# A change to a kernel

A Trainium2 kernel in raw Bass. Each change is traced through the code before it is run; then its result is given, and at the end why.

## The inputs

From the reference program:

~~~python
kernel_name = 'mk_xattn_seq_d4_seqx_r8_2d69d7'
~~~

The reference program's inputs, by name, type and shape:

~~~text
x: float32 [4, 512, 128]
ctx_1024: float32 [4, 154, 128]
itok_BxS2_4_31999: int32 [4, 154]
ctxb_2048x64: float32 [4, 154, 64]
L0_xattn_A: float32 [64, 64]
L0_xattn_Bmat: float32 [128, 64]
L0_xattn_Cmat: float32 [64, 128]
L0_xattn_W_in: float32 [128, 128]
L0_xattn_b_in: float32 [128]
L0_xattn_W_qkv: float32 [384, 128]
L0_xattn_b_qkv: float32 [384]
L0_xattn_W_o: float32 [128, 128]
L0_xattn_b_o: float32 [128]
L0_xattn_W_prog: float32 [128, 64]
L0_xattn_b_prog: float32 [128]
L0_xattn_g1: float32 [128]
L0_xattn_beta1: float32 [128]
L0_xattn_g2: float32 [128]
L0_xattn_beta2: float32 [128]
L1_xattn_W_qkv: float32 [384, 128]
L1_xattn_b_qkv: float32 [384]
L1_xattn_W_o: float32 [128, 128]
L1_xattn_b_o: float32 [128]
L1_xattn_ln_gamma: float32 [128]
L1_xattn_ln_beta: float32 [128]
L2_xattn_ln1_g: float32 [128]
L2_xattn_ln1_b: float32 [128]
L2_xattn_w_qkv: float32 [384, 128]
L2_xattn_w_prj1: float32 [128, 128]
L2_xattn_b_prj1: float32 [128]
L2_xattn_ln2_g: float32 [128]
L2_xattn_ln2_b: float32 [128]
L2_xattn_w_q: float32 [128, 128]
L2_xattn_w_kv: float32 [256, 128]
L2_xattn_w_prj2: float32 [128, 128]
L2_xattn_b_prj2: float32 [128]
L2_xattn_ln3_g: float32 [128]
L2_xattn_ln3_b: float32 [128]
L2_xattn_w_fc1: float32 [512, 128]
L2_xattn_b_fc1: float32 [512]
L2_xattn_w_fc2: float32 [128, 512]
L2_xattn_b_fc2: float32 [128]
L3_xattn_ln_g: float32 [128]
L3_xattn_ln_b: float32 [128]
L3_xattn_wq: float32 [128, 1024]
L3_xattn_bq: float32 [1024]
L3_xattn_wkv: float32 [128, 2048]
L3_xattn_bkv: float32 [2048]
L3_xattn_wo: float32 [1024, 128]
L3_xattn_bo: float32 [128]
~~~

## The kernel

This version passes the check below. Parts that the changes do not touch are left out, as marked.

~~~python
from contextlib import ExitStack
import numpy as np
import concourse.bass as bass
from concourse import mybir
F32 = mybir.dt.float32
BF16 = mybir.dt.bfloat16
ACT = mybir.ActivationFunctionType
ALU = mybir.AluOpType
AXX = mybir.AxisListType.X
B, T, D = 4, 512, 128
KV, KP = 154, 160
KL = KV - 128
C = 128
NCH = T // C
TOK = B * C
S = 64
HID = 512
EPS = 1e-5
HS3 = 64
E3 = 1024
BIG = -1.0e38
QPART = (0, 0, 0, 1, 1, 2)
KPART = (0, 1, 2, 0, 1, 0)
NCOMBO = len(QPART)
class Layer:
    def __init__(self, name, heads, hd, own_keys=False, causal=False):
        self.name, self.heads, self.hd = name, heads, hd
        self.own_keys, self.causal = own_keys, causal
        self.packs = heads // 4
        self.wide = hd == HS3
        self.per_tile = 1 if hd == 16 else 2
    def leftover(self, c):
        return not self.own_keys and not (self.causal and c == 0)
    def units(self, c):
        out = [("left", 0, 0)] if self.leftover(c) else []
        blocks = range(c + 1) if self.own_keys else range(1)
        return out + [("full", p, k) for p in range(self.packs) for k in blocks]
# ... lines 38 to 41 left out
    def keys(self, c):
        if self.own_keys:
            return (c + 1) * C
        return KV if self.leftover(c) else C
# ... lines 46 to 53 left out
L0 = Layer("L0", 8, 16)
L1 = Layer("L1", 16, 8)
L2S = Layer("L2S", 16, 8, own_keys=True, causal=True)
L2X = Layer("L2X", 16, 8)
L3 = Layer("L3", 16, HS3, causal=True)
ORDER = [L0, L1, L2S, L2X, L3]
# ... lines 60 to 76 left out
    at, out = 0, {}
# ... lines 78 to 83 left out
        self.kind, self.args = kind, args
        self.g0, self.g1, self.mx, self.u, self.f, self.l, self.o = g0, g1, mx, u, f, l, o
        self.nm, self.sp, self.ld, self.ln, self.xd, self.fi, self.op = nm, sp, ld, ln, xd, fi, op
def make_plan():
    count = dict.fromkeys("g0 g1 mx u f l o nm sp ld ln xd fi op".split(), 0)
# ... lines 89 to 163 stand in the diff
        last_block = k == (c if layer.own_keys else 0)
# ... lines 165 to 243 stand in the diff
    ctx = ExitStack()
    def sb(name, shape, dt=F32):
        return ctx.enter_context(nc.sbuf_tensor(name, shape, dt))
    def sem(name):
        return ctx.enter_context(nc.semaphore(name))
    with ctx:
# ... lines 250 to 254 left out
        def P(name):
            for (at, _), t in zip(places, par):
                if name in at:
                    o, n = at[name]
                    return t[:, o:o + n]
            raise KeyError(name)
# ... lines 261 to 263 left out
        X = sb("residual", [128, NCH, B, D])
        Z = sb("normed", [128, B, D])
        XT = sb("normedT", [128, TOK])
        QF = sb("projected", [128, B * KP])
        SPL = sb("parts", [128, 3, B * KP], BF16)
        QS = sb("query_stack", [128, 2, 8, TOK], BF16)
# ... lines 270 to 279 stand in the diff
        early_at, n_early = columns(EARLY)
        EA = ARENA[:, 3 * T * B:3 * T * B + n_early]
        def early(name):
            o, n = early_at[name]
            return EA[:, o:o + n].rearrange("p (b n) -> p b n", b=B)
        VW = sb("values", [128, B * 16 * 16 + B * 4 * 128])
# ... lines 286 to 289 left out
        VAR = sb("values_arena", [128, B * 16 * 65])
        V0 = VAR[:, 0:B * 8 * 32].rearrange("p (b h n) -> p b h n", b=B, h=8)
        V0L = VAR[:, B * 8 * 32:2 * B * 8 * 32].rearrange("p (b k n) -> p b k n", b=B, k=2)
        VS = VAR[:, 0:B * NCH * 256].rearrange("p (b c h n) -> p b c h n", b=B, c=NCH, h=16)
        V3 = VAR[:, 0:B * 16 * 65].rearrange("p (b h n) -> p b h n", b=B, h=16)
        ZC = sb("normed_ctx", [128, B, KP])
        CT0, CT3 = VAR[:, 2 * B * 256:2 * B * 256 + B * KP].rearrange("p (b n) -> p b n", b=B), ZC
# ... lines 297 to 301 left out
        NMX = sb("negmax", [128, 2, 16])
        NMR = sb("negmax_rest", [128, 16])
        NM3 = sb("negmax_parts", [128, 2, 128], BF16)
        NMT = sb("negmaxT", [128, 2, 128], BF16)
        REC = sb("reciprocals", [128, 16])
        ST = sb("stats", [128, B, 6])
        MV = sb("mean_var", [128, B, 2])
        RS = sb("rstd", [128, 3, B])
        PM = sb("probs_sum", [128, B])
        SB = sb("scaled_bias", [128, 16])
        parts_dram = nc.dram_tensor("parts_dram", [3, 128, B * KP], BF16).ap()
        banks = [ctx.enter_context(nc.psum_tensor(f"bank{i}", [128, 512], F32)) for i in range(8)]
        MB, SBK, OB, G0, G1 = banks[0:2], banks[2:4], banks[4:6], banks[6], banks[7]
        early_in, consts_in, x_in = sem("early_loaded"), sem("consts_loaded"), sem("x_loaded")
        par_in = [sem(f"params_loaded{i}") for i in range(3)]
        stored, stacked, out_done = sem("parts_stored"), sem("stack_loaded"), sem("output_stored")
        g0_full, g0_free = sem("g0_full"), sem("g0_free")
        g1_full, g1_free = sem("g1_full"), sem("g1_free")
        mx_full, mx_free = sem("max_scores_full"), sem("max_scores_free")
        nm_ready = sem("negmax_ready")
        s_full, p_ready, pv_done, o_free = sem("scores_full"), sem("probs_ready"), sem("probs_used"), sem("attended_free")
        dve_step, pool_step = sem("dve_step"), sem("pool_step")
        var_ready, rstd_ready, z_ready = sem("var_ready"), sem("rstd_ready"), sem("z_ready")
        split_ready, operand_ready, fills, x_done = sem("split_ready"), sem("operand_ready"), sem("fills"), sem("x_done")
        bias_ready = sem("scaled_bias_ready")
        au_ready, silu_ready, y_ready, states_ready = sem("au_ready"), sem("silu_ready"), sem("y_ready"), sem("states_ready")
        def wait(eng, s, n):
            if n > 0:
                eng.wait_ge(s, n)
# ... lines 331 to 348 left out
        def _(sp):
            sp.dma_start(EA[:, :], early_dram[:, :]).then_inc(early_in, 16)
            sp.dma_start(shared[:, 0:places[0][1]], params_dram[0][:, :]).then_inc(par_in[0], 16)
            sp.dma_start(par[1][:, :], params_dram[1][:, :]).then_inc(par_in[1], 16)
            sp.dma_start(con[:, :], consts_dram[:, :]).then_inc(consts_in, 16)
            for c in range(NCH):
# ... lines 355 to 368 stand in the diff
                        wait(sp, pv_done, last_use(layer))
                    for k in range(NCOMBO):
                        part = parts_dram[(QPART if what == "q" else KPART)[k], :, 0:n]
# ... lines 372 to 394 left out
        def _(pool):
            steps = [0]
            def link(ins):
                steps[0] += 1
                ins.then_inc(pool_step, 1)
                pool.wait_ge(pool_step, steps[0])
            def put(out, value):
                link(nc.gpsimd.memset(out, value))
            def last_put(out, value, n):
                nc.gpsimd.memset(out, value).then_inc(fills, 1)
                pool.wait_ge(fills, n)
            def ones_left(t, at, width, stride):
# ... lines 407 to 413 stand in the diff
                        put(QS[:, :, :, :].rearrange("p a g n -> p (a g n)").bitcast(F32), 0.0)
                        put(KAW[:, :], 0.0)
# ... lines 416 to 419 left out
                    elif name == "layer 1":
# ... lines 421 to 424 left out
                        for ones in ones_left(VAL, 8, 8, 32):
                            put(ones, 1.0)
# ... lines 427 to 448 stand in the diff
                        pool.wait_ge(fills, 1)
                    pool.wait_ge(var_ready, st.ln + 1)
                    nc.gpsimd.tensor_tensor(RS[0:p, 1, :], RS[0:p, 0, :], RS[0:p, 2, :], ALU.pow).then_inc(rstd_ready, 1)
        @block.tensor
        def _(pe):
            def mm(out, lhsT, rhs, start=True, stop=True):
                return nc.tensor.matmul(out, lhsT, rhs, start=start, stop=stop, skip_group_check=True)
# ... lines 456 to 461 left out
            for st in plan:
# ... lines 463 to 486 left out
                elif k == "own_values":
                    pe.wait_ge(g0_free, st.g0)
                    for b in range(B):
# ... lines 490 to 500 stand in the diff
                    parameters(f"{layer.name}wk")
                    src = operand(layer).rearrange("p b n -> p (b n)")
                    for half in range(2):
                        wait(pe, g1_free, st.g1 + half)
                        mm(G1[:, 0:2 * KP], P(f"{layer.name}wk"), src[:, half * 2 * KP:(half + 1) * 2 * KP]).then_inc(g1_full, 1)
# ... lines 506 to 519 stand in the diff
                        ins = mm(G0[:, b * D:(b + 1) * D], src[:, b, 0:128], w)
                    ins.then_inc(g0_full, 1)
                    pe.wait_ge(g0_free, st.g0 + 1)
                    n = layer.packs * layer.hd
                    for j in range(4):
                        wj = w.rearrange("p (k j d) -> p k j d", j=4, d=layer.hd)[:, :, j, :]
                        for b in range(B):
# ... lines 527 to 553 stand in the diff
                        o = (h - h0) * n
                        q = q_op(layer, i, h, b)
# ... lines 556 to 564 left out
                elif k == "negmaxT":
                    layer, b = st.args
                    pe.wait_ge(nm_ready, st.nm)
# ... lines 568 to 577 stand in the diff
                        for p in range(layer.packs):
                            out = bank[:, p * C:(p + 1) * C]
# ... lines 580 to 586 left out
                    else:
                        for j in range(4):
# ... lines 589 to 592 left out
                            if layer.masked_block(c) == kb:
                                mm(out, K("identb"), K("maskT"), start=False, stop=False)
# ... lines 595 to 607 stand in the diff
                    if layer.own_keys:
# ... lines 609 to 682 left out
                elif k == "mlp2":
                    c = st.args[0]
                    pe.wait_ge(g1_free, st.g1)
# ... lines 686 to 697 stand in the diff
                                                  CTX3[:, (4 * half + t) * 128:(4 * half + t + 1) * 128], P("ident"))
                    ins.then_inc(g0_full, 1)
# ... lines 700 to 706 left out
        def _(act):
            def affine_copy(out, in_, bias=None, scale=1.0):
                if bias is None:
                    return nc.scalar.activation(out, in_, ACT.Copy, scale=scale)
                return nc.scalar.activation(out, in_, ACT.Identity, bias=bias, scale=scale)
            act.wait_ge(par_in[0], 16)
            act.wait_ge(par_in[1], 16)
            for st in plan:
                k = st.kind
                if k == "project":
# ... lines 717 to 724 left out
                    elif layer is L1:
                        act.wait_ge(bias_ready, 1)
                        bias = SB[:, 1:2]
# ... lines 728 to 739 stand in the diff
                    wait(act, g0_full, st.g0)
                    for half in range(2):
                        act.wait_ge(g1_full, st.g1 + half + 1)
# ... lines 743 to 763 stand in the diff
                        w = layer.packs * C
# ... lines 765 to 785 left out
                elif k == "scan":
                    for t in range(1, T):
                        c, col = divmod(t - 1, C)
                        act.wait_ge(y_ready, t)
                        nc.scalar.activation(ZT[0:S, t, :], MB[c % 2][0:S, col * B:(col + 1) * B], ACT.Silu)\
# ... lines 791 to 801 stand in the diff
            steps = [0]
            def link(ins):
                steps[0] += 1
                ins.then_inc(dve_step, 1)
                dve.wait_ge(dve_step, steps[0])
            def over_batches(row):
                return row.unsqueeze(1).broadcast_to([128, B, D])
# ... lines 809 to 821 left out
            for st in plan:
                k = st.kind
                if k == "ln":
                    what, c = st.args
                    p = 32 if what == "ctxl" else 128
                    src = X[:, c, :, :] if what == "x" else early(what)
# ... lines 828 to 833 stand in the diff
                    for b in range(B):
# ... lines 835 to 840 stand in the diff
                        ins = nc.vector.tensor_scalar(Z[0:p, b, :], src[0:p, b, :], MV[0:p, b, 0:1], RS[0:p, 1, b:b + 1],
# ... lines 842 to 858 left out
                elif k == "turn":
# ... lines 860 to 864 left out
                    else:
                        g, be = {L0: ("L0g1", "L0be1"), "u": ("L0g2", "L0be2"), L2S: ("L2g1", "L2b1"),
# ... lines 867 to 888 stand in the diff
                        .then_inc(g0_free, 1)
                    dve.wait_ge(g0_full, st.g0 + 2)
                    for j in range(4):
                        r = slice(32 * j, 32 * j + KL)
                        ins = nc.vector.tensor_copy(vl[r, :, :, 32 * j:32 * j + hd],
# ... lines 894 to 916 stand in the diff
                    nc.vector.tensor_reduce(NMX[:, b % 2, h0:h0 + n_h],
# ... lines 918 to 924 stand in the diff
                    split3([NM3[:, b % 2, 16 * s:16 * s + n] for s in range(3)], NMX[:, b % 2, 0:n], NMR[:, 0:n])\
                        .then_inc(nm_ready, 1)
                elif k == "attended1":
# ... lines 928 to 932 left out
                    nc.vector.tensor_tensor(CTK[:, b % 2, :].rearrange("p (h n) -> p h n", n=hd), w[:, :, 0:hd],
                                            REC[:, 0:n].unsqueeze(2).broadcast_to([128, n, hd]), ALU.mult).then_inc(g0_free, 1)
                elif k in ("back", "state_out", "mlp2"):
# ... lines 936 to 947 stand in the diff
                    link(nc.vector.tensor_tensor(X[:, c, :, :], Z[:, :, :], over_batches(P("L1g")), ALU.mult))
                    nc.vector.tensor_tensor(X[:, c, :, :], X[:, c, :, :], over_batches(P("L1b")), ALU.add).then_inc(x_done, 1)
# ... lines 950 to 960 left out
                                                ALU.add).then_inc(states_ready, 1)
# ... lines 962 to 968 stand in the diff
                    rec = REC[:, 4 * p:4 * p + 4]
                    link(nc.vector.reciprocal(rec, w[:, :, HS3]))
# ... lines 971 to 977 stand in the diff
                                            ALU.add).then_inc(g0_free, 1)
# ... lines 979 to 997 left out
    ctx = a["ctx_1024"]
# ... lines 999 to 1038 left out
        for n, cols in names:
# ... lines 1040 to 1047 left out
        for part in range(3):
            maxsel[16 * part + h, h] = 1
            leftsel[16 * part + h, h // 4, h % 4] = 1
    later = (r[None, :] > q[:, None])
    left = (r[:, None] % 32 > q[None, :])
# ... lines 1053 to 1064 left out
~~~

## The check

Each version is built for the chip and then run in the instruction-level simulator with its race detector on. The run must end, and the outputs must be finite and agree with the reference within bounds. A version can fail by a data race, a semaphore race, a deadlock, NaN or inf, wrong values, a read of memory that it has not written, or a refusal by the build. The simulator fills memory that was never written with NaN and refuses most reads of bytes that still belong to an earlier tile.

## Change 1, to the kernel above

~~~diff
--- before.py
+++ after.py
@@ -89,75 +89,89 @@
     plan = []
     ended = {}
     closed = [0]
+    needs = {}
+    fill_no = {}
+    todo, urgent = [], []
     def add(kind, *args, **events):
         plan.append(Step(kind, args, **count))
         for k, n in events.items():
             count[k] += n
-    def split(layer, what, i):
-        add("split", layer, what, i, sp=1, ld=layer.per_tile * NCOMBO)
-    def front(layer, i, c):
-        def norm():
-            if layer is not L1:
-                add("ln", "x", c, ln=1)
-        def project():
-            add("turn", layer, c, g0=1)
-            if layer is L3:
-                add("project3", c, g1=8)
-                return
-            add("project", layer, "q", g1=1)
-            split(layer, "q", i)
-            if layer.own_keys:
-                add("project", layer, "k", g1=1)
-                split(layer, "k", i)
-                add("own_values", c, g0=1)
-        return norm, project
-    def key_prep(layer):
-        if layer in (L0, L3):
-            add("operand", layer, op=1)
-        if layer is L3:
-            add("keys3", g1=16)
-        else:
+    def later(kind, *args, **events):
+        return lambda: add(kind, *args, **events)
+    def split(layer, what, i, fill):
+        add("split", layer, what, i, fill_no[fill], sp=1, ld=layer.per_tile * NCOMBO)
+    def norm(what, c):
+        return [later("ln", what, c), later("norm", what, c, ln=1)]
+    def project(layer, what, i, fill):
+        add("project", layer, what, g1=1)
+        split(layer, what, i, fill)
+        needs["stack", i] = count["ld"]
+    def own_values(i, c):
+        add("own_values", c, fill_no["own keys"], g0=1)
+        needs["values", i] = count["g0"]
+    def front(i):
+        layer, c = instances[i]
+        out = [] if layer is L1 else norm("x", c)
+        out.append(later("turn", layer, c, g0=1))
+        if layer is not L3:
+            out.append(lambda: project(layer, "q", i, "start"))
+        if layer.own_keys:
+            out += [lambda: project(layer, "k", i, "own keys"), lambda: own_values(i, c)]
+        return out
+    def project3(c, b):
+        def half(h):
+            add("project3", c, b, h, g1=1)
+            needs["queries", c, b] = count["g1"]
+        return [lambda: half(0), lambda: half(1)]
+    def key_prep(layer, fill):
+        def keys():
             add("keys", layer, g1=2)
-            split(layer, "k", 0)
-    def value_prep(layer):
-        add("values3" if layer is L3 else "values", layer, g0=12 if layer is L3 else 2)
-    def attention(layer, i, c, hooks):
+            split(layer, "k", 0, fill)
+            needs["keys", layer.name] = count["ld"]
+        return [keys]
+    def value_prep(layer, fill):
+        def values():
+            add("values", layer, fill_no[fill], g0=2)
+            needs["values", layer.name] = count["g0"]
+        return [values]
+    def keys3(t):
+        add("keys3", t, fill_no["layer 3"], g1=2)
+        needs["keys", L3.name] = count["g1"]
+    def values3(b, part):
+        add("values3", b, part, fill_no["layer 3"], g0=1)
+        needs["values", L3.name] = count["g0"]
+    def fill(name, pieces=1):
+        def piece(k):
+            add("fill", name, k, pieces, fi=int(k == pieces - 1))
+            fill_no[name] = count["fi"]
+        return [lambda k=k: piece(k) for k in range(pieces)]
+    def mlp(c):
+        return norm("x", c) + [later("turn", "mlp", c, g0=1), later("mlp1", c, g1=4), later("mlp2", c, g0=1, xd=1)]
+    def back(layer, c):
+        out = [later("back", layer, c, g0=1, xd=1)]
+        if layer is L0:
+            out += norm("x", c) + [later("turn", "u", c, g0=1), later("u1", g1=1), later("u2", c, g0=1)]
+        if layer is L1:
+            out += norm("x", c) + [later("affine", c, xd=1)]
+        if layer is L2X:
+            out += mlp(c)
+        return out
+    def maxima(batch, at, n):
+        i, layer, c, b = batch
         n_banks = len(layer.max_banks(c))
-        units = layer.units(c)
-        def maxima(b, at, n):
-            lo, hi = n_banks * at // n, n_banks * (at + 1) // n
-            for m in range(lo, hi):
-                add("max", layer, i, c, b, m, mx=1)
-        maxima(0, 0, 1)
-        add("negmax", layer, i, 0, nm=1)
-        add("negmaxT", layer, 0, g1=1)
-        held = None
-        for b in range(B):
-            for k, unit in enumerate(units):
-                full = unit[0] == "full"
-                add("score", layer, i, c, b, unit, u=1, f=int(full), l=int(not full))
-                scored = plan[-1]
-                if held is not None:
-                    attend(layer, c, *held)
-                if b + 1 < B:
-                    maxima(b + 1, k, len(units))
-                if not layer.wide:
-                    if b and k == 1:
-                        add("attended1", layer, b - 1, closed[0], g0=1)
-                    if b and k == 2:
-                        add("attended2", layer, b - 1, g1=1)
-                held = (b, unit, scored)
-            if b + 1 < B:
-                add("negmax", layer, i, b + 1, nm=1)
-                add("negmaxT", layer, b + 1, g1=1)
-            for hook in hooks.get(b, []):
-                hook()
-        attend(layer, c, *held)
-        ended[i] = count["f"]
-        if not layer.wide:
-            add("attended1", layer, B - 1, closed[0], g0=1)
-            add("attended2", layer, B - 1, g1=1)
-    def attend(layer, c, b, unit, scored):
+        for m in range(n_banks * at // n, n_banks * (at + 1) // n):
+            if layer.wide:
+                loads, g1 = 0, max(needs["queries", c, b], needs["keys", L3.name])
+            else:
+                loads, g1 = max(needs["stack", i], 0 if layer.own_keys else needs["keys", layer.name]), 0
+            add("max", layer, i, c, b, m, loads, g1, mx=1)
+    def negmax(batch):
+        add("negmax", batch[1], batch[3], nm=1)
+    def negmaxT(batch):
+        add("negmaxT", batch[1], batch[3], g1=1)
+        needs["negmax"] = count["g1"]
+    def attend(batch, unit, scored):
+        i, layer, c, b = batch
         if unit[0] == "left":
             return
         _, p, k = unit
@@ -165,79 +179,123 @@
         last_pack = p == layer.packs - 1
         closes = last_block and (layer.wide or last_pack)
         opens = k == 0 and (layer.wide or p == 0)
-        add("attend", layer, c, b, p, k, scored, opens, last_block, o=int(closes))
+        values = needs["values", i if layer.own_keys else layer.name]
+        add("attend", layer, c, b, p, k, scored, opens, last_block, values, o=int(closes))
         if closes:
             closed[0] = scored.f + 1
         if layer.wide:
             add("weigh3", c, b, p, closed[0])
+            if p % 2:
+                urgent.append(later("turn3", b, p // 2, count["o"], g0=1))
             if last_pack:
-                for half in range(2):
-                    add("turn3", b, half, g0=1)
-                add("out3", c, b, g0=1, xd=1)
-    def fill(name):
-        add("fill", name, fi=1)
-    fill("start")
-    add("ln", "ctx", 0, ln=1)
-    add("ctx_turn", 0, g0=1)
-    add("ln", "ctxl", 0, ln=1)
-    add("ctx_turn", 1, g0=1)
-    key_prep(L0)
-    value_prep(L0)
-    def state_input(c):
-        add("ln", "x", c, ln=1)
-        add("turn", "u", c, g0=1)
-        add("u1", g1=1)
-        add("u2", c, g0=1)
+                urgent.append(later("out3", c, b, g0=1, xd=1))
+    def run(first, end, tasks):
+        batches = [(i, *instances[i], b) for i in range(first, end) for b in range(B)]
+        maxima(batches[0], 0, 1)
+        negmax(batches[0])
+        negmaxT(batches[0])
+        held = before = None
+        for n, batch in enumerate(batches):
+            i, layer, c, b = batch
+            following = batches[n + 1] if n + 1 < len(batches) else None
+            todo.extend(tasks(i, b))
+            units = layer.units(c)
+            n_units = len(units)
+            spread = max(1, n_units - 2)
+            turned = needs["negmax"]
+            for k, unit in enumerate(units):
+                turn_now = following and k == n_units - 1
+                if turn_now and n_units > 3:
+                    negmaxT(following)
+                add("score", layer, i, c, b, unit, turned, u=1, f=int(unit[0] == "full"), l=int(unit[0] == "left"))
+                scored = plan[-1]
+                if turn_now and n_units <= 3:
+                    negmaxT(following)
+                if held is not None:
+                    attend(*held)
+                held = (batch, unit, scored)
+                if following and k < spread:
+                    maxima(following, k, spread)
+                    if k == spread - 1:
+                        negmax(following)
+                if urgent:
+                    urgent.pop(0)()
+                if before and not before[1].wide:
+                    if k == 1:
+                        add("attended1", before[1], before[3], closed[0], g0=1)
+                    if k == 2:
+                        add("attended2", before[1], before[3], g1=1)
+                        if before[3] == B - 1:
+                            first, *rest = back(before[1], before[2])
+                            urgent.append(first)
+                            todo.extend(rest)
+                slots = (B - b) * n_units - k
+                for _ in range(min(len(todo), max(1, -(-len(todo) // slots))) if b or k else 0):
+                    todo.pop(0)()
+            if b == B - 1:
+                ended[i] = count["f"]
+            before = batch
+        attend(*held)
+        i, layer, c, b = before
+        if layer.wide:
+            while urgent:
+                urgent.pop(0)()
+        else:
+            add("attended1", layer, b, closed[0], g0=1)
+            add("attended2", layer, b, g1=1)
+            todo.extend(back(layer, c))
+    def flush():
+        while todo:
+            todo.pop(0)()
     instances = [(layer, c) for layer in ORDER for c in range(NCH)]
-    fronts = [front(layer, i, c) for i, (layer, c) in enumerate(instances)]
-    fronts[0][0]()
-    fronts[0][1]()
-    for i, (layer, c) in enumerate(instances):
-        hooks = {}
-        ahead = i + 1 < len(instances) and not (layer is L0 and c == NCH - 1) \
-            and not (layer is L2X and c == NCH - 1) and layer is not L3
-        if ahead:
-            hooks[0] = [fronts[i + 1][0]]
-            hooks[1] = [fronts[i + 1][1]]
+    at = {layer.name: NCH * n for n, layer in enumerate(ORDER)}
+    todo += fill("start")
+    for n, what in enumerate(("ctx", "ctxl")):
+        todo += norm(what, 0) + [later("ctx_turn", n, g0=1)]
+    todo.append(later("operand", L0, op=1))
+    todo += key_prep(L0, "start") + front(0) + value_prep(L0, "start")
+    flush()
+    def tasks0(i, b):
+        return front(i + 1) if b == 0 and i + 1 < NCH else []
+    run(0, NCH, tasks0)
+    todo += fill("layer 1") + key_prep(L1, "layer 1") + value_prep(L1, "layer 1")
+    flush()
+    add("scan")
+    for k in range(NCH):
+        add("state_out", k, g0=1, xd=1)
+    todo += front(at["L1"])
+    flush()
+    steps3 = [lambda t=t: keys3(t) for t in range(8)] + \
+        [lambda b=b, part=part: values3(b, part) for b in range(B) for part in range(3)]
+    def tasks1(i, b):
+        layer, c = instances[i]
+        if i + 1 == at["L3"]:
+            return front(i + 1) if b == B - 1 else steps3[(c - 1)::NCH - 1] if b == 0 else []
+        if b > 0:
+            return []
+        out = front(i + 1)
         if layer is L1 and c == 0:
-            hooks[3] = [lambda: fill("own keys")]
-            hooks[2] = [lambda: add("late_params")]
+            out += [later("late_params")] + fill("own keys", 6)
         if layer is L2S and c == 1:
-            hooks[2] = [lambda: key_prep(L2X)]
-            hooks[3] = [lambda: value_prep(L2X)]
+            out += key_prep(L2X, "layer 1") + value_prep(L2X, "layer 1")
         if layer is L2X and c == 0:
-            hooks[2] = [lambda: fill("layer 3")]
-            hooks[3] = [lambda: key_prep(L3)]
-        attention(layer, i, c, hooks)
-        if layer is not L3:
-            add("back", layer, c, g0=1, xd=int(layer is not L1))
-        if layer is L1:
-            add("ln", "x", c, ln=1)
-            add("affine", c, xd=1)
-        if layer is L0:
-            state_input(c)
-        if layer is L0 and c == NCH - 1:
-            fill("layer 1")
-            key_prep(L1)
-            value_prep(L1)
-            add("scan")
-            for k in range(NCH):
-                add("state_out", k, g0=1, xd=1)
-            fronts[i + 1][0]()
-            fronts[i + 1][1]()
-        if layer is L2X and c == NCH - 1:
-            fill("layer 3 left")
-            value_prep(L3)
-            for k in range(NCH):
-                add("ln", "x", k, ln=1)
-                add("turn", "mlp", k, g0=1)
-                add("mlp1", k, g1=4)
-                add("mlp2", k, g0=1, xd=1)
-            fronts[i + 1][0]()
-            fronts[i + 1][1]()
-        if layer is L3 and c < NCH - 1:
-            fronts[i + 1][0]()
-            fronts[i + 1][1]()
+            out += fill("layer 3", 6) + [later("operand", L3, op=1)]
+        if layer is L2X and c > 0:
+            out += steps3[(c - 1)::NCH - 1]
+        return out
+    run(at["L1"], at["L3"], tasks1)
+    for b in range(B):
+        urgent += project3(0, b)
+    while urgent:
+        urgent.pop(0)()
+    def tasks3(i, b):
+        c = instances[i][1]
+        out = project3(c, B - 1) if b == 0 and c else []
+        if c + 1 < NCH:
+            out += front(i + 1) if b == 0 else project3(c + 1, b - 1)
+        return out
+    run(at["L3"], len(instances), tasks3)
+    flush()
     return plan, dict(count), ended
 def build(nc, x_dram, early_dram, params_dram, consts_dram, out_dram):
     plan, total, ended = make_plan()
@@ -270,10 +328,11 @@
         Q3 = QS[:, :, :, :].rearrange("p a g n -> p (a g n)").bitcast(F32).rearrange("p (g n) -> p g n", g=8)
         KAW = sb("key_stack", [128, 16 * B * KP // 2])
         KA = KAW[:, :].bitcast(BF16).rearrange("p (h n) -> p h n", h=16)
-        V3L = KAW[:, 0:B * 4 * 260].rearrange("p (b k n) -> p b k n", b=B, k=4)
-        ARENA = sb("own_key_stack", [128, 16 * B * T // 2])
-        KS = ARENA[:, :].bitcast(BF16).rearrange("p (c h n) -> p c h n", c=NCH, h=16)
+        ARENA = sb("own_key_stack", [128, 16 * B * T // 2 + 64])
+        KS = ARENA[:, 0:16 * B * T // 2].bitcast(BF16).rearrange("p (c h n) -> p c h n", c=NCH, h=16)
         K3 = ARENA[:, 0:16 * B * KP].rearrange("p (h n) -> p h n", h=16)
+        V3L = ARENA[:, 16 * B * KP:16 * (B * KP + 260)].rearrange("p (b k n) -> p b k n", b=B, k=4)
+        HT = ARENA[:, 16 * (B * KP + 260):16 * (B * KP + 260) + 4 * TOK].rearrange("p (j n) -> p j n", j=4)
         UT = ARENA[:, 0:T * B].rearrange("p (t b) -> p t b", b=B)
         ZT = ARENA[:, T * B:2 * T * B].rearrange("p (t b) -> p t b", b=B)
         SS = ARENA[:, 2 * T * B:3 * T * B].rearrange("p (b t) -> p b t", b=B)
@@ -355,14 +414,14 @@
                 sp.dma_start(X[:, c, :, :], x_dram[:, c * C:(c + 1) * C, :].rearrange("b t f -> t b f")).then_inc(x_in, 16)
             for st in plan:
                 if st.kind == "split":
-                    layer, what, i = st.args
+                    layer, what, i, filled = st.args
                     n = TOK if what == "q" or layer.own_keys else B * KP
                     rows = layer.hd
                     sp.wait_ge(split_ready, st.sp + 1)
                     wait(sp, stacked, 16 * st.ld)
                     sp.dma_start(parts_dram[:, :, 0:n].rearrange("s p n -> p s n"), SPL[:, :, 0:n]).then_inc(stored, 16)
                     sp.wait_ge(stored, 16 * (st.sp + 1))
-                    wait(sp, fills, st.fi)
+                    sp.wait_ge(fills, filled)
                     if what == "q":
                         wait(sp, pv_done, ended.get(i - 2, 0))
                     elif not layer.own_keys:
@@ -407,7 +466,8 @@
                 return [t[32 * j:32 * j + KL, :, :, j * stride + at:j * stride + at + width] for j in range(4)]
             for st in plan:
                 if st.kind == "fill":
-                    name, n = st.args[0], st.fi + 1
+                    name, piece, pieces = st.args
+                    n = st.fi + 1
                     if name == "start":
                         put(RS[:, 2, :], -0.5)
                         put(NM3[:, :, :], 0.0)
@@ -427,22 +487,27 @@
                         pool.wait_ge(g0_free, st.g0)
                         last_put(ZT[0:S, 0, :], 0.0, n)
                     elif name == "own keys":
-                        pool.wait_ge(g0_full, st.g0)
-                        pool.wait_ge(x_done, st.xd)
-                        pool.wait_ge(pv_done, st.f - 1)
-                        put(VS[:, :, :, :, 8:16].rearrange("p b c h n -> p (b c h) n"), 1.0)
-                        last_put(ARENA[:, :], 0.0, n)
+                        if piece == 0:
+                            pool.wait_ge(g0_full, st.g0)
+                            pool.wait_ge(x_done, st.xd)
+                            put(VS[:, :, :, :, 8:16].rearrange("p b c h n -> p (b c h) n"), 1.0)
+                        w = ARENA.shape[1] // pieces
+                        part = ARENA[:, piece * w:ARENA.shape[1] if piece == pieces - 1 else (piece + 1) * w]
+                        if piece < pieces - 1:
+                            put(part, 0.0)
+                        else:
+                            last_put(part, 0.0, n)
                     elif name == "layer 3":
-                        pool.wait_ge(pv_done, st.f - 3)
-                        put(V3[:, :, :, 64:65], 1.0)
-                        last_put(ARENA[:, 0:16 * B * KP], 0.0, n)
-                    elif name == "layer 3 left":
-                        pool.wait_ge(pv_done, st.f)
-                        put(V3L[:, :, :, :], 0.0)
-                        ones = ones_left(V3L, HS3, 1, 65)
-                        for o in ones[:-1]:
-                            put(o, 1.0)
-                        last_put(ones[-1], 1.0, n)
+                        if piece == 0:
+                            pool.wait_ge(pv_done, ended[3 * NCH - 1])
+                            put(V3[:, :, :, 64:65], 1.0)
+                        w = 16 * (B * KP + 260) // pieces
+                        put(ARENA[:, piece * w:16 * (B * KP + 260) if piece == pieces - 1 else (piece + 1) * w], 0.0)
+                        if piece == pieces - 1:
+                            ones = ones_left(V3L, HS3, 1, 65)
+                            for o in ones[:-1]:
+                                put(o, 1.0)
+                            last_put(ones[-1], 1.0, n)
                 elif st.kind == "ln":
                     p = 32 if st.args[0] == "ctxl" else 128
                     if st.ln == 0:
@@ -490,11 +555,14 @@
                         ins = mm(G0[:, b * D:(b + 1) * D], XT[:, b * C:(b + 1) * C], P("L2Swv"))
                     ins.then_inc(g0_full, 1)
                 elif k == "project3":
-                    pe.wait_ge(g0_free, st.g0)
+                    c, b, half = st.args
+                    pe.wait_ge(g0_free, st.g0)
+                    pe.wait_ge(g1_free, st.g1)
                     parameters("L3wq")
-                    for t in range(8):
-                        pe.wait_ge(g1_free, st.g1 + t)
-                        mm(G1[:, :], P("L3wq")[:, t * 128:(t + 1) * 128], XT[:, :]).then_inc(g1_full, 1)
+                    for t in range(4):
+                        w = (4 * half + t) * 128
+                        ins = mm(G1[:, t * C:(t + 1) * C], P("L3wq")[:, w:w + 128], XT[:, b * C:(b + 1) * C])
+                    ins.then_inc(g1_full, 1)
                 elif k == "keys":
                     layer = st.args[0]
                     wait(pe, operand_ready, st.op)
@@ -506,14 +574,13 @@
                 elif k == "keys3":
                     pe.wait_ge(operand_ready, st.op)
                     parameters("L3wk")
-                    src = CT3[:, :, :].rearrange("p b n -> p (b n)")
-                    for t in range(8):
-                        for half in range(2):
-                            pe.wait_ge(g1_free, st.g1 + 2 * t + half)
-                            mm(G1[:, 0:2 * KP], P("L3wk")[:, t * 128:(t + 1) * 128],
-                               src[:, half * 2 * KP:(half + 1) * 2 * KP]).then_inc(g1_full, 1)
+                    src, t = CT3[:, :, :].rearrange("p b n -> p (b n)"), st.args[0]
+                    for half in range(2):
+                        pe.wait_ge(g1_free, st.g1 + half)
+                        mm(G1[:, 0:2 * KP], P("L3wk")[:, t * 128:(t + 1) * 128],
+                           src[:, half * 2 * KP:(half + 1) * 2 * KP]).then_inc(g1_full, 1)
                 elif k == "values":
-                    layer = st.args[0]
+                    layer, _ = st.args
                     src, w = operand(layer), P(f"{layer.name}wv")
                     wait(pe, g0_free, st.g0)
                     for b in range(B):
@@ -527,27 +594,23 @@
                             ins = mm(G0[32 * j:32 * j + 32, b * n:(b + 1) * n], src[:, b, 128:KP], wj)
                     ins.then_inc(g0_full, 1)
                 elif k == "values3":
-                    g = st.g0
+                    b, part, _ = st.args
                     w = P("L3wv")
-                    for b in range(B):
-                        for half in range(2):
-                            pe.wait_ge(g0_free, g)
-                            mm(G0[:, :], CT3[:, b, 0:128], w[:, half * 512:(half + 1) * 512]).then_inc(g0_full, 1)
-                            g += 1
-                        pe.wait_ge(g0_free, g)
+                    pe.wait_ge(g0_free, st.g0)
+                    if part < 2:
+                        ins = mm(G0[:, :], CT3[:, b, 0:128], w[:, part * 512:(part + 1) * 512])
+                    else:
                         for j in range(4):
                             wj = w.rearrange("p (k j d) -> p k j d", j=4, d=HS3)[:, :, j, :]
                             ins = mm(G0[32 * j:32 * j + 32, 0:256], CT3[:, b, 128:KP], wj)
-                        ins.then_inc(g0_full, 1)
-                        g += 1
+                    ins.then_inc(g0_full, 1)
                 elif k == "max":
-                    layer, i, c, b, m = st.args
+                    layer, i, c, b, m, loads, g1 = st.args
                     h0, n_h = layer.max_banks(c)[m]
                     n = layer.keys(c)
-                    if b == 0 and m == 0:
-                        wait(pe, stacked, 16 * st.ld)
-                        wait(pe, g1_free, st.g1)
-                        wait(pe, fills, st.fi)
+                    if m == 0:
+                        wait(pe, stacked, 16 * loads)
+                        wait(pe, g1_free, g1)
                     wait(pe, mx_free, st.mx - 1)
                     bank = MB[st.mx % 2]
                     for h in range(h0, h0 + n_h):
@@ -568,10 +631,10 @@
                     pe.wait_ge(g1_free, st.g1)
                     mm(G1[:, 0:C], NM3[:, b % 2, :], K("identb")).then_inc(g1_full, 1)
                 elif k == "score":
-                    layer, i, c, b, unit = st.args
+                    layer, i, c, b, unit, turned = st.args
                     kind, p, kb = unit
                     if unit == layer.units(c)[0]:
-                        pe.wait_ge(g1_free, st.g1)
+                        pe.wait_ge(g1_free, turned)
                     wait(pe, p_ready, st.u - 1)
                     bank = SBK[st.u % 2]
                     if kind == "left":
@@ -595,13 +658,12 @@
                             ins = mm(out, K("maxsel")[:, h * 128:(h + 1) * 128], NMT[:, b % 2, :], start=False)
                     ins.then_inc(s_full, 1)
                 elif k == "attend":
-                    layer, c, b, p, kb, scored, opens, last = st.args
+                    layer, c, b, p, kb, scored, opens, last, values = st.args
                     pe.wait_ge(p_ready, scored.u + 1)
                     if opens:
                         wait(pe, o_free, st.o - 1)
                         if b == 0:
-                            pe.wait_ge(g0_free, st.g0)
-                            wait(pe, fills, st.fi)
+                            pe.wait_ge(g0_free, values)
                     bank = OB[st.o % 2]
                     left = layer.leftover(c)
                     pr, pl = PR[:, scored.f % 3, :], PL[:, (scored.l - 1) % 2, p * C:(p + 1) * C]
@@ -686,12 +748,12 @@
                     pe.wait_ge(g0_free, st.g0)
                     for b in range(B):
                         for j in range(4):
-                            ins = mm(G0[:, b * D:(b + 1) * D], Q3[:, 4 * (c % 2) + j, b * C:(b + 1) * C],
+                            ins = mm(G0[:, b * D:(b + 1) * D], HT[:, j, b * C:(b + 1) * C],
                                      P("fc2")[:, j * 128:(j + 1) * 128], start=j == 0, stop=j == 3)
                     ins.then_inc(g0_full, 1)
                 elif k == "turn3":
-                    b, half = st.args
-                    pe.wait_ge(o_free, st.o)
+                    b, half, packs = st.args
+                    pe.wait_ge(o_free, packs)
                     pe.wait_ge(g0_free, st.g0)
                     for t in range(4):
                         ins = nc.tensor.transpose(G0[:, t * C:(t + 1) * C],
@@ -728,12 +790,14 @@
                     affine_copy(QF[:, 0:TOK], G1[:, :], bias, float(layer.hd) ** -0.5 if what == "q" else 1.0)\
                         .then_inc(g1_free, 1)
                 elif k == "project3":
-                    act.wait_ge(pv_done, st.f)
-                    act.wait_ge(g0_full, st.g0)
+                    c, b, half = st.args
                     act.wait_ge(bias_ready, 2)
-                    for t in range(8):
-                        act.wait_ge(g1_full, st.g1 + t + 1)
-                        affine_copy(Q3[:, t, :], G1[:, :], SB[:, 2 + t:3 + t], HS3 ** -0.5).then_inc(g1_free, 1)
+                    act.wait_ge(g1_full, st.g1 + 1)
+                    for t in range(4):
+                        u = 4 * half + t
+                        ins = affine_copy(Q3[:, u, b * C:(b + 1) * C], G1[:, t * C:(t + 1) * C],
+                                          SB[:, 2 + u:3 + u], HS3 ** -0.5)
+                    ins.then_inc(g1_free, 1)
                 elif k == "keys":
                     layer = st.args[0]
                     wait(act, split_ready, st.sp)
@@ -743,21 +807,21 @@
                         affine_copy(QF[:, half * 2 * KP:(half + 1) * 2 * KP], G1[:, 0:2 * KP],
                                     None if layer is L2X else P(f"{layer.name}bk")).then_inc(g1_free, 1)
                 elif k == "keys3":
-                    act.wait_ge(fills, st.fi)
+                    t, filled = st.args
+                    act.wait_ge(fills, filled)
                     act.wait_ge(par_in[2], 16)
-                    for t in range(8):
-                        for half in range(2):
-                            act.wait_ge(g1_full, st.g1 + 2 * t + half + 1)
-                            cols = slice(half * 2 * KP, (half + 1) * 2 * KP)
-                            affine_copy(K3[0:64, 2 * t, cols], G1[0:64, 0:2 * KP], P("L3bk")[0:64, t:t + 1])
-                            affine_copy(K3[64:128, 2 * t + 1, cols], G1[64:128, 0:2 * KP], P("L3bk")[64:128, t:t + 1])\
-                                .then_inc(g1_free, 1)
+                    for half in range(2):
+                        act.wait_ge(g1_full, st.g1 + half + 1)
+                        cols = slice(half * 2 * KP, (half + 1) * 2 * KP)
+                        affine_copy(K3[0:64, 2 * t, cols], G1[0:64, 0:2 * KP], P("L3bk")[0:64, t:t + 1])
+                        affine_copy(K3[64:128, 2 * t + 1, cols], G1[64:128, 0:2 * KP], P("L3bk")[64:128, t:t + 1])\
+                            .then_inc(g1_free, 1)
                 elif k == "negmaxT":
                     layer, b = st.args
                     act.wait_ge(g1_full, st.g1 + 1)
                     affine_copy(NMT[:, b % 2, :], G1[:, 0:C]).then_inc(g1_free, 1)
                 elif k == "score":
-                    layer, i, c, b, unit = st.args
+                    layer, i, c, b, unit, _ = st.args
                     act.wait_ge(s_full, st.u + 1)
                     if unit[0] == "left":
                         wait(act, pv_done, st.f - layer.packs)
@@ -791,11 +855,10 @@
                             .then_inc(silu_ready, 1)
                 elif k == "mlp1":
                     c = st.args[0]
-                    act.wait_ge(pv_done, st.f)
                     act.wait_ge(g0_full, st.g0)
                     for j in range(4):
                         act.wait_ge(g1_full, st.g1 + j + 1)
-                        nc.scalar.activation(Q3[:, 4 * (c % 2) + j, :], G1[:, :], ACT.Gelu, bias=P("bfc1")[:, j:j + 1])\
+                        nc.scalar.activation(HT[:, j, :], G1[:, :], ACT.Gelu, bias=P("bfc1")[:, j:j + 1])\
                             .then_inc(g1_free, 1)
         @block.vector
         def _(dve):
@@ -828,6 +891,7 @@
                     if what == "x":
                         dve.wait_ge(x_in, 16 * NCH)
                         wait(dve, x_done, st.xd)
+                    wait(dve, z_ready, st.ln)
                     for b in range(B):
                         ins = nc.vector.bn_stats(ST[0:p, b, :], src[0:p, b, :])
                     link(ins)
@@ -835,6 +899,10 @@
                         ins = nc.vector.bn_aggr(MV[0:p, b, :], ST[0:p, b, :])
                     link(ins)
                     nc.vector.tensor_scalar(RS[0:p, 0, :], MV[0:p, :, 1], EPS, None, ALU.add).then_inc(var_ready, 1)
+                elif k == "norm":
+                    what, c = st.args
+                    p = 32 if what == "ctxl" else 128
+                    src = X[:, c, :, :] if what == "x" else early(what)
                     dve.wait_ge(rstd_ready, st.ln + 1)
                     wait(dve, g0_full, st.g0)
                     for b in range(B):
@@ -867,22 +935,22 @@
                                  L2X: ("L2g2", "L2b2"), "mlp": ("L2g3", "L2b3"), L3: ("L3g", "L3b")}[what]
                         nc.vector.tensor_scalar(XT[:, :], G0[:, :], P(g), P(be), ALU.mult, ALU.add).then_inc(g0_free, 1)
                 elif k == "split":
-                    layer, what, i = st.args
+                    layer, what, i, _ = st.args
                     n = TOK if what == "q" or layer.own_keys else B * KP
                     dve.wait_ge(g1_free, st.g1)
                     wait(dve, stored, 16 * st.sp)
                     split3([SPL[:, s, 0:n] for s in range(3)], QF[:, 0:n], QF[:, 0:n]).then_inc(split_ready, 1)
                 elif k == "own_values":
-                    c = st.args[0]
+                    c, filled = st.args
                     dve.wait_ge(g0_full, st.g0 + 1)
-                    dve.wait_ge(fills, st.fi)
+                    dve.wait_ge(fills, filled)
                     nc.vector.tensor_copy(VS[:, :, c, :, 0:8], G0[:, :].rearrange("p (b h n) -> p b h n", b=B, h=16))\
                         .then_inc(g0_free, 1)
                 elif k == "values":
-                    layer = st.args[0]
+                    layer, filled = st.args
                     v, vl = v_ops(layer)
                     hd, n = layer.hd, layer.packs * layer.hd
-                    dve.wait_ge(fills, st.fi)
+                    dve.wait_ge(fills, filled)
                     wait(dve, pv_done, last_use(layer))
                     dve.wait_ge(g0_full, st.g0 + 1)
                     nc.vector.tensor_copy(v[:, :, :, 0:hd], G0[:, :].rearrange("p (b h n) -> p b h n", b=B, n=hd))\
@@ -894,23 +962,20 @@
                                                     G0[r, 0:B * n].rearrange("p (b k n) -> p b k n", b=B, n=hd))
                     ins.then_inc(g0_free, 1)
                 elif k == "values3":
-                    g = st.g0
-                    dve.wait_ge(fills, st.fi)
-                    for b in range(B):
-                        for half in range(2):
-                            dve.wait_ge(g0_full, g + 1)
-                            nc.vector.tensor_copy(V3[:, b, 8 * half:8 * half + 8, 0:HS3],
-                                                  G0[:, :].rearrange("p (h n) -> p h n", h=8)).then_inc(g0_free, 1)
-                            g += 1
-                        dve.wait_ge(g0_full, g + 1)
+                    b, part, filled = st.args
+                    dve.wait_ge(fills, filled)
+                    dve.wait_ge(g0_full, st.g0 + 1)
+                    if part < 2:
+                        ins = nc.vector.tensor_copy(V3[:, b, 8 * part:8 * part + 8, 0:HS3],
+                                                    G0[:, :].rearrange("p (h n) -> p h n", h=8))
+                    else:
                         for j in range(4):
                             r = slice(32 * j, 32 * j + KL)
                             ins = nc.vector.tensor_copy(V3L[r, b, :, 65 * j:65 * j + HS3],
                                                         G0[r, 0:256].rearrange("p (k n) -> p k n", k=4))
-                        ins.then_inc(g0_free, 1)
-                        g += 1
+                    ins.then_inc(g0_free, 1)
                 elif k == "max":
-                    layer, i, c, b, m = st.args
+                    layer, i, c, b, m, _, _ = st.args
                     h0, n_h = layer.max_banks(c)[m]
                     n = layer.keys(c)
                     dve.wait_ge(mx_full, st.mx + 1)
@@ -918,7 +983,7 @@
                                             MB[st.mx % 2][:, 0:n_h * n].rearrange("p (h n) -> p h n", h=n_h),
                                             AXX, ALU.max, negate=True).then_inc(mx_free, 1)
                 elif k == "negmax":
-                    layer, i, b = st.args
+                    layer, b = st.args
                     dve.wait_ge(mx_free, st.mx)
                     wait(dve, fills, 1)
                     n = layer.heads
@@ -936,12 +1001,10 @@
                     c = st.args[-1]
                     bias = {"state_out": "L0bprog", "mlp2": "bfc2"}.get(k) or f"{st.args[0].name}bo"
                     dve.wait_ge(g0_full, st.g0 + 1)
-                    link(nc.vector.tensor_tensor(X[:, c, :, :], G0[:, :].rearrange("p (b n) -> p b n", b=B), X[:, c, :, :], ALU.add))
-                    ins = nc.vector.tensor_tensor(X[:, c, :, :], X[:, c, :, :], over_batches(P(bias)), ALU.add)
-                    ins.then_inc(g0_free, 1)
+                    nc.vector.tensor_tensor(X[:, c, :, :], G0[:, :].rearrange("p (b n) -> p b n", b=B), X[:, c, :, :], ALU.add)\
+                        .then_inc(g0_free, 1)
                     dve.wait_ge(g0_free, st.g0 + 1)
-                    if not (k == "back" and st.args[0] is L1):
-                        nc.vector.tensor_copy(REC[:, 0:1], MV[:, 0, 0:1]).then_inc(x_done, 1)
+                    nc.vector.tensor_tensor(X[:, c, :, :], X[:, c, :, :], over_batches(P(bias)), ALU.add).then_inc(x_done, 1)
                 elif k == "affine":
                     c = st.args[0]
                     dve.wait_ge(z_ready, st.ln)
@@ -962,7 +1025,7 @@
                 elif k == "weigh3":
                     c, b, p, closed = st.args
                     dve.wait_ge(pv_done, closed)
-                    if p == 0:
+                    if p % 2 == 0:
                         dve.wait_ge(g0_full, st.g0)
                     w = OB[(st.o - 1) % 2][:, 0:260].rearrange("p (h n) -> p h n", h=4)
                     wait(dve, o_free, st.o - 2)
@@ -971,7 +1034,7 @@
                     nc.vector.tensor_tensor(CTX3[:, p * 256:(p + 1) * 256].rearrange("p (h n) -> p h n", h=4), w[:, :, 0:HS3],
                                             rec.unsqueeze(2).broadcast_to([128, 4, HS3]), ALU.mult).then_inc(o_free, 1)
                 elif k == "turn3":
-                    b, half = st.args
+                    b, half, _ = st.args
                     dve.wait_ge(g0_full, st.g0 + 1)
                     nc.vector.tensor_tensor(C3T[:, 4 * half:4 * half + 4, :], G0[:, :].rearrange("p (t n) -> p t n", t=4),
                                             P("L3bv")[:, 4 * half:4 * half + 4].unsqueeze(2).broadcast_to([128, 4, C]),
~~~

### Trace

1. Hunks in order.
- `make_plan`: steps go through `todo`/`urgent`; `needs` and `fill_no` record semaphore targets; `ln` is split into `ln` and `norm`; batches run across instances.
- Buffers: `V3L` moves from `KAW` into `ARENA`, `HT` is new in `ARENA`, which grows by 64 columns.
- SP and Pool: `fills` targets are explicit; the fills "own keys" and "layer 3" run in six pieces.
- PE, ACT, DVE: `project3` per (c, b, half) on G1; `keys3` per t; `values3` per (b, part) on G0; `max`, `score`, `attend` and `turn3` carry targets; the MLP uses `HT` instead of `Q3`.
- DVE: `ln` waits for `z_ready`; residual adds signal `g0_free` on the first add and `x_done` on the second.

2. Do the ARENA regions overlap? `K3` is 0..16·640 = 10240. `V3L` is 10240..16·900 = 14400, and B·4·260 = 4160 = 16·260. `HT` is 14400..14400+4·512 = 16448. ARENA has 16·4·512/2+64 = 16448 columns. The three are disjoint and end exactly at the bound. Growth is 256 bytes per partition; the full space total has unprinted terms.

3. Does `HT` overwrite live `KS` (0..16384)? `mlp(0)` is emitted in instance 13. ACT writes after `g1_full` of its own matmul, which PE issues after every L2S max and score. The Trainium skill's TensorE page states that matmuls start and complete in program order, so the `KS` reads are over. For the next chunk, `act.wait_ge(g0_full, st.g0)` covers the previous `mlp2`, the reader of `HT`.

4. Fills. Own keys: w = 16448//6 = 2741; piece 0 is 0..2741, piece 3 is 8223..10964, piece 5 is 13705..16448. Layer 3: w = 2400, last piece 12000..14400, then the ones of `V3L`. Only the last piece increments `fills`, and earlier puts are linked. Can the layer 3 fill hit a live `KS` or `VS`? Piece 0 waits for `ended[3 * NCH - 1]`, that is instance 11, whose final attend is emitted at instance 12, b=0, k=0, before any pop. The removed `pv_done` in own keys guarded L1 progress, while `VS` overlays V0, V0L and CT0. The remaining `g0_full` wait covers `state_out`, which PE issues after all L0 attends. That closes.

5. Could a `needs` entry be missing when it is looked up? L0 has 3 units and front(i+1) has 4 items, popped at b0k1, b0k2, b1k0, b1k1; the lookup comes at b3k0. L2S has 6 front items and at least 4 units per batch, again early enough. The tight case is L3 c=0: after L2X the queue holds back, ln, norm, turn, mlp1, mlp2, then front(17) adds three, and b=1 adds two halves of `project3(1,0)`, entries 10 and 11. Units are 4: b0 pops 3, b1 pops 4 (8 waiting, 12 slots), b2 pops 4 (6 waiting, 8 slots). That makes 11 before b3k0 asks for `needs["queries", 1, 0]`. It is present with no slack. Later chunks have 5 units and a shorter queue.

6. Does `first, *rest = back(...)` spoil `run`'s parameter? `batches` has already been built as a list. Harmless.

7. `Q3` reuse. `project3(c+1, b-1)` is queued at batch (c, b), after the scores and maxima of (c, b-1) on PE. ACT writes after `g1_full`, so those reads are complete. The first `project3(0, b)` follows all L2X scores, so `QS` is free too. Is `XT` still the right chunk? front(16) is added at b=3 of instance 15, where the last slot is 1 and drains the queue, so its turn precedes `project3(0, ...)`; the remaining `mlp(3)` turn comes after. `project3(c, 3)` is queued ahead of the next front. A new turn's G0 transposes follow the old `XT` readers on PE; the exact DVE wait line is left out.

8. Can `stacked` at `16 * loads` be met by later DMAs? The skill's DMA page warns about increments of two in-flight DMAs on one semaphore. SP runs `wait(sp, stacked, 16 * st.ld)` before each split, so no later group starts before the earlier ones land. `needs["stack", i]` is taken after a complete split, and for L2S after the key split.

9. `ln` / `norm`. Both have the same `st.ln`, since only `norm` counts. Pool raises `rstd_ready` to st.ln+1 during `ln`. Could other DVE work damage MV, RS or ST in between? The copy reading `MV` into `REC` is gone, and a second `ln` is behind `norm` in the queue as well as behind `wait(dve, z_ready, st.ln)`. Z's old reader is covered by `g0_full`.

10. Residual adds. The first add signals `g0_free`; DVE waits for st.g0+1, then the bias add signals `x_done`. The same-engine read-after-write has its semaphore. L1's back now counts `xd=1` as well, and `affine` follows an `ln` that waits for it. PE's direct L1 transpose of X needs `x_done` rather than `g0_free`; that wait is in left-out lines.

11. Score and attend. `turned` is this batch's `negmaxT` count, always emitted earlier: with 3 units negmax is at k=0 and negmaxT at k=2; with 5, negmax at k=2 and negmaxT at k=4. `NMT` and `NM3` alternate by b and B is 4, so parity holds across instances. The removed `fills` wait in attend is carried by DVE: `values` waits for `fills` before its `g0_free`. For K3, ACT waits for `fills` before `g1_free`, and `max` waits for that count.

12. Layer 3 tail. After p=1, turn3 half 0 is queued with `count["o"]` captured at that moment, so delay does not raise its target. After p=3, half 1 and out3 pop at k=0 and k=1 of the next batch; the new half 0 comes at k=2 (c=0) or later, so `C3T` is read by out3 before the DVE rewrite, which waits for a later `g0_full`. weigh3 waits for `g0_full` at p=0 and p=2, and the previous batch's matching turn3 is already counted by then.

13. Is there a cycle? Every new target counts earlier plan entries, and each engine walks the plan in order. ACT's score f needs attends that PE issued earlier; the layer 3 fill needs an attend already emitted; `urgent` and `todo` are both drained at the end. No instruction waits for something behind it.

14. Nothing found is certain to fail. Left-out lines (the L1 turn's wait, the late parameter load, the aliases of `CTX3`) keep some doubt. The riskiest new access is ACT writing `Q3` for chunk c+1 while chunk c is still scoring; `act.wait_ge(g1_full, st.g1 + 1)` with PE's in-order completion closes it. The forecast is a pass.

Verdict before the run: it passes the check (chance of passing: 77 in 100).

### Result

The version failed with a data race.

~~~text
RaceCondition: Single-core race (core 0)
READ(residual) without proper synchronization with prior op WRITE(residual) which is DVE instruction #288, but this READ is only synchronized with DVE instructions through #287.
Prior Instruction I-16838 : DVE TensorTensor wait:S[g0_free]>=27 out=[dt.float32@residual_set+1024:[[2048, 128], [1, 512]]] in=[dt.float32@residual_set+1024:[[2048, 128], [1, 512]], dt.float32@params_0_and_2_set+517:[[4250, 128], [0, 4], [1, 128]]] op=AluOpType.add  update:S[x_done]++1
Current Instruction I-16841 : DVE TensorScalarPtr wait:S[g0_full]>=27 out=[dt.float32@normed_set:[[512, 128], [1, 128]]] in=[dt.float32@residual_set+1024:[[2048, 128], [1, 128]], dt.float32@mean_var_set:[[8, 128], [1, 1]], dt.float32@rstd_set+4:[[12, 128], [1, 1]]] op0=AluOpType.subtract reverse0=False op1=AluOpType.mult reverse1=False apply_transpose=False is_tensor_scalar_addr=False is_scalar_tensor_tensor=False is_tensor_tensor_scan=False negate_second_output=False 
~~~

## Trying a fix

The message sets a write of `residual` at +1024 against a read there. Chunk stride is B·D = 512, so both touch `X[:, 2, :, :]`. I-16838 is the new bias add of `back`, which signals `x_done`; I-16841 is the first `tensor_scalar` of `norm`. The `x_done` wait stands only in `ln`.

In `run`, instance 3 (L0, c=3) gets no tasks. At b=0, k=2, after that unit's `urgent` pop, `back(L0, 2)` goes into `urgent` while `todo.extend(rest)` fills the empty `todo`. The slot loop pops `ln` at once. At b=1, k=0 come `back`, then `norm`: the statistics also predate the update. Instances with queued fronts hide this.

The repair must queue `rest` only once `back` is emitted. A wait in `norm` alone would leave stale statistics.

~~~diff
--- before.py
+++ after.py
@@ -227,7 +227,6 @@
                         add("attended2", before[1], before[3], g1=1)
                         if before[3] == B - 1:
-                            first, *rest = back(before[1], before[2])
-                            urgent.append(first)
-                            todo.extend(rest)
+                            head, *rest = back(before[1], before[2])
+                            urgent.append(lambda head=head, rest=rest: (head(), todo.extend(rest)))
                 slots = (B - b) * n_units - k
                 for _ in range(min(len(todo), max(1, -(-len(todo) // slots))) if b or k else 0):
~~~

`back` now enters the plan before its `ln` can enter `todo`, so `ln` waits for a count that includes the bias add and `norm` follows it. Fronts already stand ahead in the queue and each instance's last slot still drains it, so the lookups in `needs` hold; layer 3 is untouched. No buffer or count total changes. The remaining risk is a later fault that this early stop hid, in the `fills`, `ARENA` reuse or left-out waits. Chance of passing: 72 in 100.

The patched version passed the check.

The pass confirms the cure on the simulator; the patched version was not run on a chip. `ln` now waits for a count that includes the bias add. No waits are added; only `rest` enters `todo` one slot later. One claim needs correcting: "The `x_done` wait stands only in `ln`" holds of `ln` against `norm`, but the "own keys" fill also has `pool.wait_ge(x_done, st.xd)`.

## Why change 1 failed

The message itself carries the rule, and the Trainium skill's VectorE page agrees: a same-engine read after write on DVE needs synchronization, here a wait or an explicit drain. Before the change, `add("back", ...)` stood before `state_input(c)`, so the `ln` always counted its `x_done`.

A chip would be harmed: by the code, `bn_stats` takes its statistics from chunk 2 before the residual update, wrong even with the race ordered (not run).

The trace in hindsight. Step 6 quoted `first, *rest = back(...)` and tested only the name shadowing; it never asked which of the two lists is popped first.

Step 5 counted "front(i+1) has 4 items" for L0. Those items hide the fault in instances 1 and 2, where an older item is popped instead. Instance 3, with `i + 1 < NCH` false, was not walked.

Step 9 asked only whether MV, RS or ST change between `ln` and `norm`, not whether X does, although `norm` rereads `src = X[:, c, :, :]` with waits on `rstd_ready` and `g0_full` only.

Step 10 said only of L1 that the `ln` waits for the `x_done` of `back`, which holds there, and did not ask whether an L0 `ln` is emitted after its `back`; `wait(dve, x_done, st.xd)` covers only what the plan had counted by then.

To carry over. When a plan splits a dependent chain over two queues, run by hand the slot that fills both, with the second queue otherwise empty, and check that the head of the chain is emitted first. A wait on a count taken at emission does not cover a producer emitted later.
